# A change to a kernel

A Trainium2 kernel in raw Bass. Each change is traced through the code before it is run; then its result is given, and at the end why.

## The inputs

From the reference program:

~~~python
kernel_name = 'mk_rec_standalone_d1_rec_r8_ae1014'
_drawn_inputs = setup_inputs
def setup_inputs(seed: int=0):
    np.random.seed(seed)
    _w = jnp.asarray
    def _rec_inputs():
        import jax
        import jax.numpy as jnp
        _rk = jax.random.key(seed)
        r_x0 = -0.000520686 + 1.00062 * jax.random.normal(jax.random.fold_in(_rk, 1), (2048, 32, 32), jnp.float32)
        return r_x0
    r_x0 = _rec_inputs()
    def _L0_rec_setup():
        import jax, jax.numpy as jnp
        import numpy as np
        B, M, D = (256, 32, 32)
        H1, H2 = (128, 64)
        def _cin_layer(x0, x, kernel):
            m = x0.shape[1]
            h_prev = x.shape[1]
            W = kernel.reshape(m, h_prev, kernel.shape[1])
            return jnp.einsum('bmd,bhd,mho->bod', x0, x, W)
        key = jax.random.key(seed)
        ks = jax.random.split(key, 5)
        x0 = jax.random.normal(ks[0], (B, M, D), dtype=jnp.float32)
        k1 = jax.random.normal(ks[1], (M * M, M), dtype=jnp.float32) * 0.05
        k2 = jax.random.normal(ks[2], (M * M, H1), dtype=jnp.float32) * 0.05
        k3 = jax.random.normal(ks[3], (M * H1, H2), dtype=jnp.float32) * 0.05
        kf = jax.random.normal(ks[4], (M + H1 + H2, 1), dtype=jnp.float32) * 0.05
        return {'x0': x0, 'k1': k1, 'k2': k2, 'k3': k3, 'kf': kf}
    _L0_rec_all = _L0_rec_setup()
    _L0_rec_in = {k: v for k, v in _L0_rec_all.items() if k in ('k1', 'k2', 'k3', 'kf')}
    del _L0_rec_all
    return {'r_x0': r_x0, 'L0_rec_k1': _L0_rec_in['k1'], 'L0_rec_k2': _L0_rec_in['k2'], 'L0_rec_k3': _L0_rec_in['k3'], 'L0_rec_kf': _L0_rec_in['kf']}
def setup_inputs(seed=0):
    import zlib
    import numpy as np
    out = dict(_drawn_inputs(seed))
    spreads = {}
    factors = {}
    for name, (base, spread) in spreads.items():
        noise = np.random.default_rng([zlib.crc32(name.encode()), seed]).standard_normal(out[name].shape)
        drawn = base * np.exp(spread * noise) if base else spread * noise
        out[name] = jnp.asarray(drawn.astype(out[name].dtype))
    for name, factor in factors.items():
        out[name] = (out[name] * factor).astype(out[name].dtype)
    return out
~~~

## The kernel

This version passes the check below.

~~~python
from contextlib import ExitStack
import numpy as np
import concourse.bass as bass
from concourse import mybir
F32 = mybir.dt.float32
BF16 = mybir.dt.bfloat16
ALU = mybir.AluOpType
ACT = mybir.ActivationFunctionType
AX = mybir.AxisListType
B, M, D = 2048, 32, 32
H1, H2 = 128, 64
G = M
Q = 4
P = Q * M
CHUNK = 512
CHUNKS = 4
SLAB = CHUNKS * CHUNK
SLABS = B * D // SLAB
PAIR = SLAB // 2
BCH = CHUNK // D
WRAP = 2 * M
NBUF = 4
PARTS = 3
K3_PARTS = 2
ZERO, A, B_, C = (0, 0), (9, 2), (6, 6), (7, 8)
UV, UW, VW, WW = range(4)
TILES = 4
FIRST = {UV: (ZERO, A), UW: (ZERO, B_), VW: (A, C), WW: (B_, C)}
SECOND = {UW: (ZERO, C), VW: (A, B_)}
HALFWAY = slice((Q - 1) * M, P)
def index(pair, q, i):
    return tuple((i + first + step * q) % M for first, step in pair)
def rows_of_tables():
    orders = [[index(FIRST[t], q, i) for q in range(Q) for i in range(M)] for t in range(TILES)]
    rows = [[a * M + c for a, c in o] for o in orders] + [[c * M + a for a, c in o] for o in orders]
    return np.array(rows + [[(p % M) * (M + 1) for p in range(P)]])
def selections():
    pick = np.zeros((M, Q, M), np.float32)
    fold = np.zeros((Q, M, M), np.float32)
    home, fix = {}, np.zeros((P, 2, 2, P), np.float32)
    for q in range(Q):
        for i in range(M):
            for m in index((B_, C), q, i):
                pick[m, q, i] += 1
                fold[q, i, m] += 1
            for n, t in enumerate((UV, WW)):
                home[frozenset(index(FIRST[t], q, i))] = (n, q * M + i)
    for source, t in enumerate((UW, VW)):
        for q in range(Q):
            for i in range(M):
                n, row = home[frozenset(index(SECOND[t], q, i))]
                fix[q * M + i, n, source, row] += 1
    return (np.tile(pick.reshape(M, P), (CHUNKS, 1)),
            np.concatenate([fix.reshape(P, 4 * P), fold.reshape(P, M)], axis=1))
def last_of(kf3):
    kz = np.zeros((P, 3 * M), np.float32)
    kz[0:H2, M] = kz[H2:, M + 1] = kf3
    kz[:, 2 * M:] = np.tile(np.eye(M, dtype=np.float32), (Q, 1))
    return kz
def wait(engine, semaphore, value):
    if not isinstance(value, int) or value > 0:
        engine.wait_ge(semaphore, value)
def cin_kernel(nc, u_rows, v_rows, x_chunks, k1g, k2t, k3p, kz, kf, pick, fixes, out, t_tab):
    with ExitStack() as ctx:
        def sb(name, shape, dt=F32):
            return ctx.enter_context(nc.sbuf_tensor(name, shape, dt))
        def pb(name, shape):
            return ctx.enter_context(nc.psum_tensor(name, shape, F32))
        def sem(name):
            return ctx.enter_context(nc.semaphore(name))
        us = [sb(f"u_{n}", [P, SLAB]) for n in range(NBUF)]
        vs = [sb(f"v_{n}", [P, SLAB]) for n in range(NBUF)]
        xc = [sb(f"xc_{n}", [P, CHUNK]) for n in range(NBUF)]
        split = [sb(f"split_{p}", [P, PARTS, CHUNK], BF16) for p in range(2)]
        low = [sb(f"low_{p}", [P, CHUNK]) for p in range(2)]
        feat = [sb(f"feat_{p}", [P, SLAB]) for p in range(2)]
        prod = [sb(f"prod_{p}", [P, TILES, SLAB]) for p in range(2)]
        ysb = [sb(f"ysb_{p}", [P, CHUNK]) for p in range(2)]
        xy = [sb(f"xy_{p}", [P, CHUNK]) for p in range(2)]
        k3s = us[NBUF - 1][:].rearrange("p (k h) -> p k h", h=H1)
        k2s = vs[NBUF - 1][:, 0:M * G]
        kzs = sb("kzs", [P, 3 * M])
        vts = sb("vts", [P, H1])
        idle = sb("idle", [P, CHUNK], BF16)
        vk = sb("vk", [H1, M + 1])
        ts = sb("ts", [M + 1, M * G])
        k1s = sb("k1s", [P, 2 * TILES + 1, G])
        tl = sb("tl", [P, TILES, G])
        tr = sb("tr", [P, TILES, G])
        td = sb("td", [M, G])
        w = sb("w", [P, TILES, 2 * G])
        wf = sb("wf", [P, G])
        kf1 = sb("kf1", [P, 1])
        pick32 = sb("pick32", [P, P])
        picks = sb("picks", [P, P], BF16)
        fixs = sb("fixs", [P, 4 * P + M])
        ones = sb("ones", [P, CHUNKS])
        sums = sb("sums", [P, SLABS * BCH])
        result = sb("result", [CHUNKS, SLABS * BCH])
        acc = [[pb(f"acc_{p}_{h}", [P, CHUNK]) for h in range(2)] for p in range(2)]
        rot = pb("rot", [P, SLAB])
        vt_ps, v_ps = acc[0][1][:, 0:H1], acc[1][1][:, 0:M]
        t_ps = [acc[0][1][2 * M * n:2 * M * n + M + 1, :] for n in range(2)]
        fixes_ps = [acc[1][h][:, 0:2 * G].rearrange("p (n g) -> p n g", g=G) for h in range(2)]
        fold_ps = [acc[1][0][2 * M:3 * M, 2 * G:3 * G], acc[1][1][0:M, 2 * G:3 * G]]
        k2_in, kf2_in, kf1_in = (sem(n) for n in ("k2_in", "kf2_in", "kf1_in"))
        kz_in, k3_in = sem("kz_in"), [sem(f"k3_in{n}") for n in range(K3_PARTS)]
        pick_in, fix_in, k1_in = sem("pick_in"), sem("fix_in"), sem("k1_in")
        first_in = [sem(f"first_in{half}") for half in range(2)]
        uv_in = [sem(f"uv_in{n}") for n in range(NBUF)]
        xc_in = [sem(f"xc_in{n}") for n in range(NBUF)]
        feat_in = [sem(f"feat_in{p}") for p in range(2)]
        t_out, t_in, td_in, lin_in = (
            sem(n) for n in ("t_out", "t_in", "td_in", "lin_in"))
        stored = sem("stored")
        cleared, idle_ready, ones_ready = sem("cleared"), sem("idle_ready"), sem("ones_ready")
        vt_ready, vts_ready, v_done, v_ready = (sem(n) for n in ("vt_ready", "vts_ready", "v_done", "v_ready"))
        t_ready, ts_ready = sem("t_ready"), sem("ts_ready")
        w_ready = [sem(f"w_ready{h}") for h in range(2)]
        fix_ready = [sem(f"fix_ready{h}") for h in range(2)]
        fixed = [sem(f"fixed{h}") for h in range(2)]
        fold_ready = [sem(f"fold_ready{h}") for h in range(2)]
        wf_ready = [sem(f"wf_ready{h}") for h in range(2)]
        picks_ready = sem("picks_ready")
        high_ready, mid_ready = sem("high_ready"), sem("mid_ready")
        low_ready, split_ready = sem("low_ready"), sem("split_ready")
        first_split = sem("first_split")
        rot_ready = sem("rot_ready")
        uv_ready = sem("uv_ready")
        squares_ready = sem("squares_ready")
        products_ready = sem("products_ready")
        feat_ready = sem("feat_ready")
        acc_ready = sem("acc_ready")
        y_ready = sem("y_ready")
        xy_ready = sem("xy_ready")
        sums_ready = sem("sums_ready")
        logits_ready, result_ready = sem("logits_ready"), [sem(f"result_ready{n}") for n in range(2)]
        block = ctx.enter_context(nc.Block())
        def rows_of(x, s, rows, columns, first=0, width=None):
            return bass.AP(tensor=x.tensor, offset=s * (P * columns) + first,
                           ap=[[columns, rows], [1, width or columns]])
        def table(left, right, count=Q):
            (a, da), (c, dc) = left, right
            return bass.AP(tensor=t_tab.tensor, offset=(a * WRAP + c) * G,
                           ap=[[(da * WRAP + dc) * G, count], [(WRAP + 1) * G, M], [1, G]])
        def store_t(engine, copy):
            engine.dma_start(whole[copy * M:(copy + 1) * M, :].rearrange("p (copy n) -> p copy n", copy=2),
                             ts[0:M, :].rearrange("p (one n) -> p one n", one=1).to_broadcast([M, 2, M * G])
                             ).then_inc(t_out, 16)
        def pair(n):
            return slice(n * PAIR, (n + 1) * PAIR)
        def chunk(c):
            return slice(c * CHUNK, (c + 1) * CHUNK)
        def quad(c):
            return slice(c * M, (c + 1) * M)
        whole = t_tab.rearrange("p m g -> p (m g)")
        K3_COUNT = M // 2 // K3_PARTS
        LOGIT_PARTS = [(0, SLABS - 1), (SLABS - 1, SLABS)]
        @block.sync
        def _(sp):
            def load_xc(s, n):
                sp.dma_start(xc[n][:], rows_of(x_chunks, s, P, CHUNK)).then_inc(xc_in[n], 16)
            def load(s, n):
                sp.dma_start(us[n][:], rows_of(u_rows, s, P, SLAB)).then_inc(uv_in[n], 16)
                sp.dma_start(vs[n][:], rows_of(v_rows, s, P, SLAB)).then_inc(uv_in[n], 16)
            for n in range(K3_PARTS):
                ks = slice(n * K3_COUNT, (n + 1) * K3_COUNT)
                sp.dma_start(k3s[:, ks, :], k3p[:, ks, :]).then_inc(k3_in[n], 16)
            load_xc(0, 0)
            sp.dma_start(k2s, k2t).then_inc(k2_in, 16)
            load_xc(1, 1)
            sp.dma_start(k1s[:], k1g).then_inc(k1_in, 16)
            for half in (1, 0):
                for r, x in ((us, u_rows), (vs, v_rows)):
                    sp.dma_start(r[0][:, pair(half)], rows_of(x, 0, P, SLAB, half * PAIR, PAIR)
                                 ).then_inc(first_in[half], 16)
                if half == 1:
                    sp.dma_start(fixs[:], fixes).then_inc(fix_in, 16)
            load_xc(2, 2)
            load(1, 1)
            sp.wait_ge(t_out, 32)
            sp.dma_start(tl[:, UW, :], table(*FIRST[UW])).then_inc(t_in, 16)
            sp.dma_start(tr[:, UW, :], table(*FIRST[UW][::-1])).then_inc(t_in, 16)
            sp.dma_start(tl[:, WW, :], table(*FIRST[WW])).then_inc(t_in, 16)
            sp.dma_start(tr[:, WW, :], table(*FIRST[WW][::-1])).then_inc(t_in, 16)
            load(2, 2)
            load_xc(3, 3)
            load(3, 3)
            def fetch(s, n):
                if isinstance(s, int) and s < NBUF + 2:
                    sp.wait_ge(first_split, s - NBUF + 1)
                else:
                    sp.wait_ge(split_ready, s - NBUF - 1)
                load_xc(s, n)
                read = 4 * (s - NBUF + 1)
                sp.wait_ge(uv_ready, read)
                sp.wait_ge(products_ready, read)
                sp.wait_ge(feat_ready, s - NBUF + 1)
                load(s, n)
            for n in range(NBUF):
                fetch(NBUF + n, n)
            with sp.Fori(2, SLABS // NBUF) as it:
                for n in range(NBUF):
                    fetch(NBUF * it + n, n)
            for n, (s0, s1) in enumerate(LOGIT_PARTS):
                sp.wait_ge(result_ready[n], 1)
                sp.dma_start(bass.AP(tensor=out.tensor, offset=s0 * CHUNKS * BCH,
                                     ap=[[BCH, CHUNKS], [CHUNKS * BCH, s1 - s0], [1, BCH]]),
                             result[:, s0 * BCH:s1 * BCH].rearrange("c (s n) -> c s n", n=BCH)).then_inc(stored, 16)
            sp.wait_ge(stored, 32)
        @block.scalar
        def _(act):
            def square_w(s, p, n):
                nc.scalar.activation(prod[p][:, WW, pair(n)], rot[:, pair(n)], ACT.Square).then_inc(squares_ready, 1)
            def square_fields(s, p, n):
                wait(act, acc_ready, s - 1)
                nc.scalar.activation(feat[p][:], us[n][:], ACT.Square).then_inc(feat_ready, 1)
            def place_fields(s, p):
                fields = bass.AP(tensor=u_rows.tensor, offset=s * (P * SLAB), ap=[[SLAB, M], [1, SLAB]])
                act.wait_ge(feat_ready, s + 1)
                act.dma_start(feat[p][quad(1), :], fields).then_inc(feat_in[p], 16)
            def split_high(s, p, n):
                wait(act, rot_ready, s - 1)
                nc.scalar.activation(split[p][:, 0, :], xc[n][:], ACT.Copy).then_inc(high_ready, 1)
            def split_mid(s, p):
                act.wait_ge(low_ready, s + 1)
                nc.scalar.activation(split[p][:, 1, :], low[p][:], ACT.Copy).then_inc(mid_ready, 1)
            def take_y(s, p):
                act.wait_ge(acc_ready, s + 1)
                wait(act, xy_ready, s - 1)
                nc.scalar.activation(ysb[p][:], acc[p][1][:], ACT.Identity, bias=kf1[:]).then_inc(y_ready, 1)
            act.dma_start(kzs[:], kz).then_inc(kz_in, 16)
            act.dma_start(vk[:, M:M + 1], kf[M:M + H1, :]).then_inc(kf2_in, 16)
            act.dma_start(kf1[:], bass.AP(tensor=kf.tensor, offset=0, ap=[[0, CHUNKS], [1, M], [1, 1]])
                          ).then_inc(kf1_in, 16)
            act.dma_start(pick32[:], pick).then_inc(pick_in, 16)
            act.wait_ge(xc_in[0], 16)
            split_high(0, 0, 0)
            act.wait_ge(xc_in[1], 16)
            split_high(1, 1, 1)
            split_mid(0, 0)
            act.wait_ge(t_ready, 1)
            nc.scalar.copy(ts[:, CHUNK:], t_ps[1]).then_inc(ts_ready, 1)
            act.wait_ge(ts_ready, 2)
            store_t(act, 0)
            store_t(act, 1)
            split_mid(1, 1)
            act.wait_ge(rot_ready, 1)
            square_w(0, 0, 0)
            act.wait_ge(products_ready, 2)
            square_w(0, 0, 1)
            act.wait_ge(xc_in[2], 16)
            split_high(2, 0, 2)
            act.wait_ge(t_out, 32)
            act.dma_start(tl[:, VW, :], table(*FIRST[VW])).then_inc(t_in, 16)
            act.wait_ge(cleared, 2)
            act.dma_start(tr[0:HALFWAY.start, VW, :], table(*FIRST[VW][::-1], count=Q - 1)).then_inc(t_in, 16)
            act.dma_start(tl[:, UV, :], table(*FIRST[UV])).then_inc(t_in, 16)
            act.dma_start(tr[:, UV, :], table(*FIRST[UV][::-1])).then_inc(t_in, 16)
            act.wait_ge(cleared, 1)
            act.dma_start(wf[quad(1), :], ts[M:M + 1, :]).then_inc(lin_in, 16)
            for half in range(2):
                act.wait_ge(first_in[half], 32)
            split_mid(2, 0)
            square_fields(0, 0, 0)
            place_fields(0, 0)
            act.wait_ge(kf1_in, 16)
            def step(it, n):
                s = NBUF * it + n
                p, q = n % 2, (n + 1) % 2
                if not isinstance(s, int) or s >= 1:
                    take_y(s - 1, q)
                if not isinstance(s, int) or s + 1 < SLABS:
                    act.wait_ge(rot_ready, s + 2)
                    wait(act, acc_ready, s)
                    square_w(s + 1, q, 0)
                    m, turn = (n + 1) % NBUF, it + (n + 1) // NBUF
                    wait(act, uv_in[m], 32 * turn + (32 if m else 0))
                    if not isinstance(s, int) or 1 <= s < SLABS - 2:
                        after = (n + 2) % NBUF
                        act.wait_ge(xc_in[after], 16 * (it + (n + 2) // NBUF + 1))
                        split_high(s + 2, p, after)
                    square_fields(s + 1, q, m)
                    act.wait_ge(products_ready, 4 * (s + 1) + 2)
                    square_w(s + 1, q, 1)
                    place_fields(s + 1, q)
                    if not isinstance(s, int) or 1 <= s < SLABS - 2:
                        split_mid(s + 2, p)
            for n in range(NBUF):
                step(0, n)
            with act.Fori(1, SLABS // NBUF - 1) as it:
                for n in range(NBUF):
                    step(it, n)
            for n in range(NBUF):
                step(SLABS // NBUF - 1, n)
            take_y(SLABS - 1, (SLABS - 1) % 2)
            s0, s1 = LOGIT_PARTS[0]
            act.wait_ge(logits_ready, 1)
            nc.scalar.copy(result[:, s0 * BCH:s1 * BCH], rot[0:CHUNKS, s0 * BCH:s1 * BCH]).then_inc(result_ready[0], 1)
        @block.gpsimd
        def _(pool):
            def multiply_uv(p, n, half):
                nc.gpsimd.tensor_tensor(prod[p][:, UV, pair(half)], us[n][:, pair(half)], vs[n][:, pair(half)],
                                        ALU.mult).then_inc(uv_ready, 2)
            def split_rest(s, p, n):
                pool.wait_ge(high_ready, s + 1)
                nc.gpsimd.tensor_tensor(low[p][:], xc[n][:], split[p][:, 0, :], ALU.subtract).then_inc(low_ready, 1)
                pool.wait_ge(mid_ready, s + 1)
                nc.gpsimd.tensor_tensor(split[p][:, 2, :], low[p][:], split[p][:, 1, :], ALU.subtract
                                        ).then_inc(split_ready, 1)
            def add_tables(h, left, right):
                nc.gpsimd.tensor_tensor(w[:, :, h * G:(h + 1) * G], left, right, ALU.add).then_inc(w_ready[h], 1)
            pool.wait_ge(k1_in, 16)
            add_tables(0, k1s[:, 0:TILES, :], k1s[:, TILES:2 * TILES, :])
            pool.wait_ge(first_in[1], 32)
            multiply_uv(0, 0, 1)
            pool.wait_ge(first_in[0], 32)
            multiply_uv(0, 0, 0)
            pool.wait_ge(t_out, 32)
            pool.dma_start(td[:], bass.AP(tensor=t_tab.tensor, offset=0,
                                          ap=[[(WRAP + 1) * G, M], [1, G]])).then_inc(td_in, 16)
            split_rest(2, 0, 2)
            pool.wait_ge(t_in, 16 * 8)
            add_tables(1, tl[:], tr[:])
            def step(it, n):
                s = NBUF * it + n
                if isinstance(s, int) and s + 1 == SLABS:
                    return
                m, turn = (n + 1) % NBUF, it + (n + 1) // NBUF
                wait(pool, uv_in[m], 32 * turn + (32 if m else 0))
                wait(pool, acc_ready, s)
                for half in range(2):
                    multiply_uv((n + 1) % 2, m, half)
                if not isinstance(s, int) or 1 <= s < SLABS - 2:
                    split_rest(s + 2, n % 2, (n + 2) % NBUF)
            for n in range(NBUF):
                step(0, n)
            with pool.Fori(1, SLABS // NBUF - 1) as it:
                for n in range(NBUF):
                    step(it, n)
            for n in range(NBUF):
                step(SLABS // NBUF - 1, n)
        @block.vector
        def _(dve):
            nc.vector.memset(idle[:], 0.0).then_inc(idle_ready, 1)
            nc.vector.memset(wf[:], 0.0).then_inc(cleared, 1)
            nc.vector.memset(tr[HALFWAY, VW, :], 0.0).then_inc(cleared, 1)
            nc.vector.memset(ones[:], 0.0).then_inc(ones_ready, 1)
            dve.wait_ge(ones_ready, 1)
            for c in range(CHUNKS):
                nc.vector.memset(ones[quad(c), c:c + 1], 1.0).then_inc(ones_ready, 1)
            dve.wait_ge(vt_ready, 1)
            nc.vector.tensor_copy(vts[:], vt_ps).then_inc(vts_ready, 1)
            dve.wait_ge(v_done, 1)
            nc.vector.tensor_copy(vk[:, 0:M], v_ps).then_inc(v_ready, 1)
            def split_low(s):
                dve.wait_ge(high_ready, s + 1)
                nc.vector.tensor_tensor(low[s][:], xc[s][:], split[s][:, 0, :], ALU.subtract).then_inc(low_ready, 1)
            def split_last(s):
                dve.wait_ge(mid_ready, s + 1)
                nc.vector.tensor_tensor(split[s][:, 2, :], low[s][:], split[s][:, 1, :], ALU.subtract
                                        ).then_inc(first_split, 1)
            def columns(h):
                return slice(h * G, (h + 1) * G)
            def subtract_fixes(h):
                dve.wait_ge(fix_ready[h], 2)
                for n, t in enumerate((UV, WW)):
                    nc.vector.tensor_tensor(w[:, t, columns(h)], w[:, t, columns(h)], fixes_ps[h][:, n, :],
                                            ALU.subtract).then_inc(fixed[h], 1)
                dve.wait_ge(fixed[h], 2)
                nc.vector.tensor_scalar(w[:, WW, columns(h)], w[:, WW, columns(h)], 0.5, None, ALU.mult
                                        ).then_inc(fixed[h], 1)
            def fold_squares(h, rows, given):
                dve.wait_ge(fold_ready[h], 1)
                nc.vector.tensor_tensor(wf[rows, :], given, fold_ps[h], ALU.subtract).then_inc(wf_ready[h], 1)
            def multiply_w(s, p, n, halves=(1, 0)):
                for half in halves:
                    if isinstance(s, int) and s == 0:
                        dve.wait_ge(first_in[half], 32)
                    if half == 0:
                        dve.wait_ge(squares_ready, 2 * s + 1)
                    for t, r in ((UW, us), (VW, vs)):
                        nc.vector.tensor_tensor(prod[p][:, t, pair(half)], rot[:, pair(half)], r[n][:, pair(half)],
                                                ALU.mult).then_inc(products_ready, 1)
            def multiply_xy(s, p):
                dve.wait_ge(y_ready, s + 1)
                wait(dve, sums_ready, s - 1)
                nc.vector.tensor_tensor(xy[p][:], acc[p][0][:], ysb[p][:], ALU.mult).then_inc(xy_ready, 1)
                dve.wait_ge(xy_ready, s + 1)
                nc.vector.tensor_reduce(sums[:, bass.ds(s * BCH, BCH)], xy[p][:].rearrange("p (b d) -> p b d", d=D),
                                        AX.X, ALU.add).then_inc(sums_ready, 1)
            dve.wait_ge(pick_in, 16)
            nc.vector.tensor_copy(picks[:], pick32[:]).then_inc(picks_ready, 1)
            split_low(0)
            dve.wait_ge(t_ready, 1)
            nc.vector.tensor_copy(ts[:, 0:CHUNK], t_ps[0]).then_inc(ts_ready, 1)
            split_last(0)
            split_low(1)
            dve.wait_ge(rot_ready, 1)
            multiply_w(0, 0, 0, (1,))
            subtract_fixes(0)
            fold_squares(0, quad(2), k1s[quad(2), 2 * TILES, :])
            multiply_w(0, 0, 0, (0,))
            split_last(1)
            dve.wait_ge(rot_ready, 2)
            dve.wait_ge(uv_in[1], 32)
            multiply_w(1, 1, 1, (1,))
            subtract_fixes(1)
            dve.wait_ge(td_in, 16)
            fold_squares(1, quad(0), td[:])
            multiply_w(1, 1, 1, (0,))
            def step(it, n):
                s = NBUF * it + n
                p, q = n % 2, (n + 1) % 2
                if not isinstance(s, int) or s >= 1:
                    multiply_xy(s - 1, q)
                if not isinstance(s, int) or 1 <= s < SLABS - 1:
                    dve.wait_ge(rot_ready, s + 2)
                    m, turn = (n + 1) % NBUF, it + (n + 1) // NBUF
                    wait(dve, uv_in[m], 32 * turn + (32 if m else 0))
                    multiply_w(s + 1, q, m)
            for n in range(NBUF):
                step(0, n)
            with dve.Fori(1, SLABS // NBUF - 1) as it:
                for n in range(NBUF):
                    step(it, n)
            for n in range(NBUF):
                step(SLABS // NBUF - 1, n)
            multiply_xy(SLABS - 1, (SLABS - 1) % 2)
            s0, s1 = LOGIT_PARTS[1]
            dve.wait_ge(logits_ready, 2)
            nc.vector.tensor_copy(result[:, s0 * BCH:s1 * BCH], rot[0:CHUNKS, CHUNK:CHUNK + (s1 - s0) * BCH]
                                  ).then_inc(result_ready[1], 1)
        @block.tensor
        def _(pe):
            def rotate(p):
                for part in range(PARTS):
                    for c in range(CHUNKS):
                        mm = nc.tensor.matmul(rot[:, chunk(c)], picks[quad(c), :], split[p][quad(c), part, :],
                                              start=(part == 0), stop=(part == PARTS - 1))
                mm.then_inc(rot_ready, 1)
            def contract(s, h, p, tiles, first, count=None):
                for t in tiles:
                    if t == UV:
                        pe.wait_ge(uv_ready, 4 * s + 4)
                    elif t == WW:
                        pe.wait_ge(squares_ready, 2 * s + 2)
                    else:
                        pe.wait_ge(products_ready, 4 * s + (3 if t == UW else 4))
                    if h == 1 and t == VW and count is not None:
                        pe.wait_ge(feat_ready, s + 1)
                        pe.wait_ge(feat_in[p], count)
                    for c in range(CHUNKS):
                        nc.tensor.matmul(acc[p][h][quad(c), :], w[:, t, h * G:(h + 1) * G], prod[p][:, t, chunk(c)],
                                         start=(t == first), stop=False, skip_group_check=True)
            def features(p):
                for h, rows in ((0, slice(2 * M, 4 * M)), (1, slice(0, 2 * M))):
                    for c in range(CHUNKS):
                        mm = nc.tensor.matmul(acc[p][h][quad(c), :], wf[rows, :], feat[p][rows, chunk(c)], start=False,
                                              stop=True, skip_group_check=True)
                mm.then_inc(acc_ready, 1)
            def fixes_of(h):
                for n in range(2):
                    for source, t in enumerate((UW, VW)):
                        at = (2 * n + source) * P
                        mm = nc.tensor.matmul(fixes_ps[h][:, n, :], fixs[:, at:at + P], w[:, t, h * G:(h + 1) * G],
                                              start=(source == 0), stop=(source == 1))
                    mm.then_inc(fix_ready[h], 1)
            def fold(h):
                pe.wait_ge(fixed[h], 3)
                nc.tensor.matmul(fold_ps[h], fixs[:, 4 * P:], w[:, WW, h * G:(h + 1) * G], start=True, stop=True
                                 ).then_inc(fold_ready[h], 1)
            def logits(n):
                s0, s1 = LOGIT_PARTS[n]
                nc.tensor.matmul(rot[0:CHUNKS, n * CHUNK:n * CHUNK + (s1 - s0) * BCH], ones[:],
                                 sums[:, s0 * BCH:s1 * BCH], start=True, stop=True).then_inc(logits_ready, 1)
            def keep_clock_up(bank, times):
                with pe.Fori(0, times):
                    for _ in range(4):
                        nc.tensor.matmul(bank[:], idle[:, 0:P], idle[:], start=True, stop=True)
            pe.wait_ge(idle_ready, 1)
            keep_clock_up(acc[0][0], 2)
            pe.wait_ge(kz_in, 16)
            for n in range(K3_PARTS):
                pe.wait_ge(k3_in[n], 16)
                for j in range(K3_COUNT):
                    k = n * K3_COUNT + j
                    mm = nc.tensor.matmul(vt_ps[quad(k % Q), :], kzs[:, M - 2 * k:2 * M - 2 * k], k3s[:, k, :],
                                          start=(k < Q), stop=(k >= M // 2 - Q), skip_group_check=True)
                if n == 0:
                    keep_clock_up(acc[0][0], 1)
            mm.then_inc(vt_ready, 1)
            pe.wait_ge(vts_ready, 1)
            nc.tensor.matmul(v_ps, vts[:], kzs[:, 2 * M:], start=True, stop=True).then_inc(v_done, 1)
            pe.wait_ge(v_ready, 1)
            pe.wait_ge(kf2_in, 16)
            pe.wait_ge(k2_in, 16)
            for n in range(2):
                mm = nc.tensor.matmul(t_ps[n], vk[:], k2s[:, n * CHUNK:(n + 1) * CHUNK], start=True, stop=True)
            mm.then_inc(t_ready, 1)
            pe.wait_ge(picks_ready, 1)
            pe.wait_ge(first_split, 1)
            rotate(0)
            pe.wait_ge(w_ready[0], 1)
            pe.wait_ge(fix_in, 16)
            fixes_of(0)
            pe.wait_ge(ts_ready, 2)
            keep_clock_up(acc[0][1], 2)
            fold(0)
            contract(0, 0, 0, (WW, UV), WW)
            pe.wait_ge(first_split, 2)
            pe.wait_ge(products_ready, 4)
            rotate(1)
            contract(0, 0, 0, (UW, VW), WW)
            pe.wait_ge(w_ready[1], 1)
            fixes_of(1)
            contract(0, 1, 0, (UW, VW), UW)
            fold(1)
            contract(0, 1, 0, (UV, WW), UW)
            pe.wait_ge(feat_ready, 1)
            pe.wait_ge(feat_in[0], 16)
            for h in range(2):
                pe.wait_ge(wf_ready[h], 1)
            pe.wait_ge(lin_in, 16)
            features(0)
            def step(it, n):
                s = NBUF * it + n
                p = n % 2
                if not isinstance(s, int) or s + 1 < SLABS:
                    pe.wait_ge(split_ready, s)
                    pe.wait_ge(products_ready, 4 * s + 4)
                    pe.wait_ge(squares_ready, 2 * s + 2)
                    rotate((n + 1) % 2)
                wait(pe, xy_ready, s - 1)
                for h in range(2):
                    contract(s, h, p, (UV, WW, UW, VW), UV, 32 * it + 16 * (n // 2 + 1))
                features(p)
            for n in range(1, NBUF):
                step(0, n)
            with pe.Fori(1, SLABS // NBUF - 1) as it:
                for n in range(NBUF):
                    step(it, n)
            for n in range(NBUF):
                step(SLABS // NBUF - 1, n)
            pe.wait_ge(ones_ready, 1 + CHUNKS)
            pe.wait_ge(sums_ready, SLABS - 1)
            logits(0)
            pe.wait_ge(sums_ready, SLABS)
            logits(1)
def kernel(r_x0, L0_rec_k1, L0_rec_k2, L0_rec_k3, L0_rec_kf):
    import concourse.bacc as bacc
    from concourse.bass_utils import run_bass_kernel_spmd
    x = np.asarray(r_x0).transpose(1, 0, 2).reshape(M, SLABS, SLAB).transpose(1, 0, 2)
    pick, fixes = selections()
    k1g = np.asarray(L0_rec_k1)[rows_of_tables()]
    k1g[TILES + VW, HALFWAY] = 0
    def shifted(shift):
        first, step = shift
        return np.ascontiguousarray(x[:, [(i + first + step * q) % M for q in range(Q) for i in range(M)]])
    arrays = {
        "u_rows": shifted(ZERO),
        "v_rows": shifted(A),
        "x_chunks": np.ascontiguousarray(x.reshape(SLABS, M, CHUNKS, CHUNK).transpose(0, 2, 1, 3)),
        "k1g": np.ascontiguousarray(k1g.transpose(1, 0, 2)),
        "k2t": np.ascontiguousarray(np.asarray(L0_rec_k2).T),
        "k3p": np.ascontiguousarray(np.asarray(L0_rec_k3).reshape(M // 2, 2, H1, H2).transpose(1, 3, 0, 2)
                                    ).reshape(P, M // 2, H1),
        "kz": last_of(np.asarray(L0_rec_kf)[M + H1:, 0]),
        "kf": np.ascontiguousarray(L0_rec_kf),
        "pick": pick,
        "fixes": fixes,
    }
    nc = bacc.Bacc("TRN2", target_bir_lowering=False, num_devices=1)
    ins = [nc.dram_tensor(n, a.shape, mybir.dt.from_np(a.dtype), kind="ExternalInput").ap()
           for n, a in arrays.items()]
    out = nc.dram_tensor("logit", (B, 1), F32, kind="ExternalOutput").ap()
    t_tab = nc.dram_tensor("t_tab", (WRAP, WRAP, G), F32, kind="Internal").ap()
    cin_kernel(nc, *ins, out, t_tab)
    return run_bass_kernel_spmd(nc, [arrays], core_ids=[0]).results[0]["logit"]
~~~

## The check

Each version is built for the chip and then run in the instruction-level simulator with its race detector on. The run must end, and the outputs must be finite and agree with the reference within bounds. A version can fail by a data race, a semaphore race, a deadlock, NaN or inf, wrong values, a read of memory that it has not written, or a refusal by the build. The simulator fills memory that was never written with NaN and refuses most reads of bytes that still belong to an earlier tile.

## Change 1, to the kernel above

~~~diff
--- before.py
+++ after.py
@@ -75,7 +75,7 @@
         low = [sb(f"low_{p}", [P, CHUNK]) for p in range(2)]
         feat = [sb(f"feat_{p}", [P, SLAB]) for p in range(2)]
         prod = [sb(f"prod_{p}", [P, TILES, SLAB]) for p in range(2)]
-        ysb = [sb(f"ysb_{p}", [P, CHUNK]) for p in range(2)]
+        x1sb = [sb(f"x1sb_{p}", [P, CHUNK]) for p in range(2)]
         xy = [sb(f"xy_{p}", [P, CHUNK]) for p in range(2)]
         k3s = us[NBUF - 1][:].rearrange("p (k h) -> p k h", h=H1)
         k2s = vs[NBUF - 1][:, 0:M * G]
@@ -87,7 +87,7 @@
         k1s = sb("k1s", [P, 2 * TILES + 1, G])
         tl = sb("tl", [P, TILES, G])
         tr = sb("tr", [P, TILES, G])
-        td = sb("td", [M, G])
+        td = sb("td", [P, G])
         w = sb("w", [P, TILES, 2 * G])
         wf = sb("wf", [P, G])
         kf1 = sb("kf1", [P, 1])
@@ -102,14 +102,13 @@
         vt_ps, v_ps = acc[0][1][:, 0:H1], acc[1][1][:, 0:M]
         t_ps = [acc[0][1][2 * M * n:2 * M * n + M + 1, :] for n in range(2)]
         fixes_ps = [acc[1][h][:, 0:2 * G].rearrange("p (n g) -> p n g", g=G) for h in range(2)]
-        fold_ps = [acc[1][0][2 * M:3 * M, 2 * G:3 * G], acc[1][1][0:M, 2 * G:3 * G]]
+        fold_ps = [acc[1][0][0:M, 2 * G:3 * G], acc[1][1][M:2 * M, 2 * G:3 * G]]
         k2_in, kf2_in, kf1_in = (sem(n) for n in ("k2_in", "kf2_in", "kf1_in"))
         kz_in, k3_in = sem("kz_in"), [sem(f"k3_in{n}") for n in range(K3_PARTS)]
         pick_in, fix_in, k1_in = sem("pick_in"), sem("fix_in"), sem("k1_in")
         first_in = [sem(f"first_in{half}") for half in range(2)]
         uv_in = [sem(f"uv_in{n}") for n in range(NBUF)]
         xc_in = [sem(f"xc_in{n}") for n in range(NBUF)]
-        feat_in = [sem(f"feat_in{p}") for p in range(2)]
         t_out, t_in, td_in, lin_in = (
             sem(n) for n in ("t_out", "t_in", "td_in", "lin_in"))
         stored = sem("stored")
@@ -131,7 +130,8 @@
         products_ready = sem("products_ready")
         feat_ready = sem("feat_ready")
         acc_ready = sem("acc_ready")
-        y_ready = sem("y_ready")
+        x1_done = sem("x1_done")
+        x1_ready = sem("x1_ready")
         xy_ready = sem("xy_ready")
         sums_ready = sem("sums_ready")
         logits_ready, result_ready = sem("logits_ready"), [sem(f"result_ready{n}") for n in range(2)]
@@ -187,21 +187,19 @@
             load_xc(3, 3)
             load(3, 3)
             def fetch(s, n):
-                if isinstance(s, int) and s < NBUF + 2:
-                    sp.wait_ge(first_split, s - NBUF + 1)
-                else:
-                    sp.wait_ge(split_ready, s - NBUF - 1)
-                load_xc(s, n)
-                read = 4 * (s - NBUF + 1)
-                sp.wait_ge(uv_ready, read)
-                sp.wait_ge(products_ready, read)
-                sp.wait_ge(feat_ready, s - NBUF + 1)
+                sp.wait_ge(acc_ready, s - NBUF + 1)
                 load(s, n)
+                if not isinstance(s, int) or s + 1 < SLABS:
+                    load_xc(s + 1, (n + 1) % NBUF)
+            sp.wait_ge(first_split, 1)
+            load_xc(NBUF, 0)
             for n in range(NBUF):
                 fetch(NBUF + n, n)
-            with sp.Fori(2, SLABS // NBUF) as it:
+            with sp.Fori(2, SLABS // NBUF - 1) as it:
                 for n in range(NBUF):
                     fetch(NBUF * it + n, n)
+            for n in range(NBUF):
+                fetch(SLABS - NBUF + n, n)
             for n, (s0, s1) in enumerate(LOGIT_PARTS):
                 sp.wait_ge(result_ready[n], 1)
                 sp.dma_start(bass.AP(tensor=out.tensor, offset=s0 * CHUNKS * BCH,
@@ -215,20 +213,16 @@
             def square_fields(s, p, n):
                 wait(act, acc_ready, s - 1)
                 nc.scalar.activation(feat[p][:], us[n][:], ACT.Square).then_inc(feat_ready, 1)
-            def place_fields(s, p):
-                fields = bass.AP(tensor=u_rows.tensor, offset=s * (P * SLAB), ap=[[SLAB, M], [1, SLAB]])
-                act.wait_ge(feat_ready, s + 1)
-                act.dma_start(feat[p][quad(1), :], fields).then_inc(feat_in[p], 16)
             def split_high(s, p, n):
                 wait(act, rot_ready, s - 1)
                 nc.scalar.activation(split[p][:, 0, :], xc[n][:], ACT.Copy).then_inc(high_ready, 1)
             def split_mid(s, p):
                 act.wait_ge(low_ready, s + 1)
                 nc.scalar.activation(split[p][:, 1, :], low[p][:], ACT.Copy).then_inc(mid_ready, 1)
-            def take_y(s, p):
-                act.wait_ge(acc_ready, s + 1)
+            def take_x1(s, p):
+                act.wait_ge(x1_done, s + 1)
                 wait(act, xy_ready, s - 1)
-                nc.scalar.activation(ysb[p][:], acc[p][1][:], ACT.Identity, bias=kf1[:]).then_inc(y_ready, 1)
+                nc.scalar.copy(x1sb[p][:], acc[p][0][:]).then_inc(x1_ready, 1)
             act.dma_start(kzs[:], kz).then_inc(kz_in, 16)
             act.dma_start(vk[:, M:M + 1], kf[M:M + H1, :]).then_inc(kf2_in, 16)
             act.dma_start(kf1[:], bass.AP(tensor=kf.tensor, offset=0, ap=[[0, CHUNKS], [1, M], [1, 1]])
@@ -258,18 +252,16 @@
             act.dma_start(tl[:, UV, :], table(*FIRST[UV])).then_inc(t_in, 16)
             act.dma_start(tr[:, UV, :], table(*FIRST[UV][::-1])).then_inc(t_in, 16)
             act.wait_ge(cleared, 1)
-            act.dma_start(wf[quad(1), :], ts[M:M + 1, :]).then_inc(lin_in, 16)
+            act.dma_start(wf[quad(2), :], ts[M:M + 1, :]).then_inc(lin_in, 16)
             for half in range(2):
                 act.wait_ge(first_in[half], 32)
             split_mid(2, 0)
             square_fields(0, 0, 0)
-            place_fields(0, 0)
-            act.wait_ge(kf1_in, 16)
             def step(it, n):
                 s = NBUF * it + n
                 p, q = n % 2, (n + 1) % 2
                 if not isinstance(s, int) or s >= 1:
-                    take_y(s - 1, q)
+                    take_x1(s - 1, q)
                 if not isinstance(s, int) or s + 1 < SLABS:
                     act.wait_ge(rot_ready, s + 2)
                     wait(act, acc_ready, s)
@@ -283,7 +275,6 @@
                     square_fields(s + 1, q, m)
                     act.wait_ge(products_ready, 4 * (s + 1) + 2)
                     square_w(s + 1, q, 1)
-                    place_fields(s + 1, q)
                     if not isinstance(s, int) or 1 <= s < SLABS - 2:
                         split_mid(s + 2, p)
             for n in range(NBUF):
@@ -293,7 +284,7 @@
                     step(it, n)
             for n in range(NBUF):
                 step(SLABS // NBUF - 1, n)
-            take_y(SLABS - 1, (SLABS - 1) % 2)
+            take_x1(SLABS - 1, (SLABS - 1) % 2)
             s0, s1 = LOGIT_PARTS[0]
             act.wait_ge(logits_ready, 1)
             nc.scalar.copy(result[:, s0 * BCH:s1 * BCH], rot[0:CHUNKS, s0 * BCH:s1 * BCH]).then_inc(result_ready[0], 1)
@@ -317,7 +308,7 @@
             pool.wait_ge(first_in[0], 32)
             multiply_uv(0, 0, 0)
             pool.wait_ge(t_out, 32)
-            pool.dma_start(td[:], bass.AP(tensor=t_tab.tensor, offset=0,
+            pool.dma_start(td[quad(1), :], bass.AP(tensor=t_tab.tensor, offset=0,
                                           ap=[[(WRAP + 1) * G, M], [1, G]])).then_inc(td_in, 16)
             split_rest(2, 0, 2)
             pool.wait_ge(t_in, 16 * 8)
@@ -383,9 +374,11 @@
                         nc.vector.tensor_tensor(prod[p][:, t, pair(half)], rot[:, pair(half)], r[n][:, pair(half)],
                                                 ALU.mult).then_inc(products_ready, 1)
             def multiply_xy(s, p):
-                dve.wait_ge(y_ready, s + 1)
+                dve.wait_ge(x1_ready, s + 1)
+                dve.wait_ge(acc_ready, s + 1)
                 wait(dve, sums_ready, s - 1)
-                nc.vector.tensor_tensor(xy[p][:], acc[p][0][:], ysb[p][:], ALU.mult).then_inc(xy_ready, 1)
+                nc.vector.scalar_tensor_tensor(xy[p][:], acc[p][1][:], kf1[:], x1sb[p][:], ALU.add, ALU.mult
+                                               ).then_inc(xy_ready, 1)
                 dve.wait_ge(xy_ready, s + 1)
                 nc.vector.tensor_reduce(sums[:, bass.ds(s * BCH, BCH)], xy[p][:].rearrange("p (b d) -> p b d", d=D),
                                         AX.X, ALU.add).then_inc(sums_ready, 1)
@@ -399,7 +392,7 @@
             dve.wait_ge(rot_ready, 1)
             multiply_w(0, 0, 0, (1,))
             subtract_fixes(0)
-            fold_squares(0, quad(2), k1s[quad(2), 2 * TILES, :])
+            fold_squares(0, quad(0), k1s[quad(0), 2 * TILES, :])
             multiply_w(0, 0, 0, (0,))
             split_last(1)
             dve.wait_ge(rot_ready, 2)
@@ -407,8 +400,9 @@
             multiply_w(1, 1, 1, (1,))
             subtract_fixes(1)
             dve.wait_ge(td_in, 16)
-            fold_squares(1, quad(0), td[:])
+            fold_squares(1, quad(1), td[quad(1), :])
             multiply_w(1, 1, 1, (0,))
+            dve.wait_ge(kf1_in, 16)
             def step(it, n):
                 s = NBUF * it + n
                 p, q = n % 2, (n + 1) % 2
@@ -439,7 +433,7 @@
                         mm = nc.tensor.matmul(rot[:, chunk(c)], picks[quad(c), :], split[p][quad(c), part, :],
                                               start=(part == 0), stop=(part == PARTS - 1))
                 mm.then_inc(rot_ready, 1)
-            def contract(s, h, p, tiles, first, count=None):
+            def contract(s, h, p, tiles, first):
                 for t in tiles:
                     if t == UV:
                         pe.wait_ge(uv_ready, 4 * s + 4)
@@ -447,18 +441,23 @@
                         pe.wait_ge(squares_ready, 2 * s + 2)
                     else:
                         pe.wait_ge(products_ready, 4 * s + (3 if t == UW else 4))
-                    if h == 1 and t == VW and count is not None:
-                        pe.wait_ge(feat_ready, s + 1)
-                        pe.wait_ge(feat_in[p], count)
                     for c in range(CHUNKS):
-                        nc.tensor.matmul(acc[p][h][quad(c), :], w[:, t, h * G:(h + 1) * G], prod[p][:, t, chunk(c)],
-                                         start=(t == first), stop=False, skip_group_check=True)
-            def features(p):
-                for h, rows in ((0, slice(2 * M, 4 * M)), (1, slice(0, 2 * M))):
-                    for c in range(CHUNKS):
-                        mm = nc.tensor.matmul(acc[p][h][quad(c), :], wf[rows, :], feat[p][rows, chunk(c)], start=False,
-                                              stop=True, skip_group_check=True)
-                mm.then_inc(acc_ready, 1)
+                        mm = nc.tensor.matmul(acc[p][h][quad(c), :], w[:, t, h * G:(h + 1) * G], prod[p][:, t, chunk(c)],
+                                              start=(t == first), stop=(first is None and t == tiles[-1]),
+                                              skip_group_check=True)
+                return mm
+            def feature(h, p, group, source, opens, closes):
+                for c in range(CHUNKS):
+                    mm = nc.tensor.matmul(acc[p][h][quad(c), :], wf[quad(group), :], source[quad(group), chunk(c)],
+                                          start=opens, stop=closes, skip_group_check=True)
+                return mm
+            def features(p, n):
+                feature(0, p, 0, feat[p], False, True).then_inc(x1_done, 1)
+                feature(1, p, 1, feat[p], False, False)
+                feature(1, 1 - p, 2, us[n + 1], True, False)
+                feature(1, p, 2, us[n], False, True).then_inc(acc_ready, 1)
+                feature(0, 1 - p, 0, feat[1 - p], True, False)
+                feature(1, 1 - p, 1, feat[1 - p], False, False)
             def fixes_of(h):
                 for n in range(2):
                     for source, t in enumerate((UW, VW)):
@@ -517,12 +516,11 @@
             contract(0, 1, 0, (UW, VW), UW)
             fold(1)
             contract(0, 1, 0, (UV, WW), UW)
-            pe.wait_ge(feat_ready, 1)
-            pe.wait_ge(feat_in[0], 16)
             for h in range(2):
                 pe.wait_ge(wf_ready[h], 1)
             pe.wait_ge(lin_in, 16)
-            features(0)
+            pe.wait_ge(feat_ready, 2)
+            features(0, 0)
             def step(it, n):
                 s = NBUF * it + n
                 p = n % 2
@@ -532,9 +530,17 @@
                     pe.wait_ge(squares_ready, 2 * s + 2)
                     rotate((n + 1) % 2)
                 wait(pe, xy_ready, s - 1)
-                for h in range(2):
-                    contract(s, h, p, (UV, WW, UW, VW), UV, 32 * it + 16 * (n // 2 + 1))
-                features(p)
+                tiles = (UV, WW, UW, VW)
+                if n % 2 == 1:
+                    contract(s, 0, p, tiles, None).then_inc(x1_done, 1)
+                    contract(s, 1, p, tiles, None).then_inc(acc_ready, 1)
+                    return
+                contract(s, 0, p, tiles, UV)
+                contract(s, 1, p, tiles[:-1], UV)
+                pe.wait_ge(feat_ready, s + 2)
+                pe.wait_ge(xy_ready, s)
+                contract(s, 1, p, tiles[-1:], UV)
+                features(p, n)
             for n in range(1, NBUF):
                 step(0, n)
             with pe.Fori(1, SLABS // NBUF - 1) as it:
~~~

### Trace

1. The hunks, in order.
- `ysb` becomes `x1sb`, same shape; `td` grows to `[P, G]`.
- `fold_ps` moves to partitions 0:32 of `acc[1][0]` and 32:64 of `acc[1][1]`.
- `feat_in` goes; `y_ready` becomes `x1_done` and `x1_ready`.
- `fetch` waits on `acc_ready` alone, and loads `xc` one slab ahead.
- `place_fields` goes; `take_x1` copies `acc[p][0]` after `x1_done`.
- The linear row lands in `wf[quad(2)]`; the `kf1_in` wait moves to VectorE.
- `td` is filled and read on `quad(1)`; folds write `wf` quads 0 and 1.
- `multiply_xy` becomes a `scalar_tensor_tensor` on `acc[p][1]`, `kf1`, `x1sb`.
- `contract` returns its last matmul; `features(p, n)` runs six groups of K=32 matmuls covering slabs s and s+1; odd steps skip it.

2. Values of `wf` and `feat`. In `us`, `ZERO` gives row `(i + 0) % M` in every quad, so each quad holds the 32 fields and each quad of `feat` their squares. `wf[quad(0)]` is `k1s[quad(0), 2 * TILES, :]` minus fold 0; that table row is `(p % M) * (M + 1)`, equal in all quads. `wf[quad(1)]` is `td[quad(1)]`, written by the pool DMA under `td_in`, minus fold 1. `wf[quad(2)]` meets raw `us[n][quad(2)]`. All three terms match the old ones, and `(acc1 + kf1) * x1` equals the old product.

3. `wf` writers. The DMA into quad 2 follows `act.wait_ge(cleared, 1)`. The fold into quad 0 is on VectorE after the memset, with waits on `fix_ready` and `fold_ready` and many instructions between. TensorE reads after `wf_ready[h]` and `lin_in`. Ordered.

4. Accumulation flags. Even s from 2 on: `contract(s, 0, p, tiles, UV)` opens, `feature(0, p, 0, …)` closes and raises `x1_done`. For the odd slab, `feature(1, 1 - p, 2, us[n + 1], True, False)` opens `acc[1][1]`, `feature(0, 1 - p, 0, …, True, False)` opens `acc[1][0]`, and `contract(…, None)` never starts again and stops on VW. Each group has one start per quad. `x1_done` and `acc_ready` each rise once per slab: s+1 after slab s.

5. Are the early writes into `acc[1]` safe from readers? At s = 0, `acc[1][h]` holds `fixes_ps` and `fold_ps`; `wf_ready[h]` comes after both reads on VectorE. At s = 2, `pe.wait_ge(xy_ready, s)` needs 2, so `multiply_xy(1)` has read `acc[1][1]`, and it had waited `x1_ready >= 2`, the copy of `acc[1][0]`. At s = 30 the same wait needs 30. Closed by that line.

6. Is `us[n + 1]` loaded? `pe.wait_ge(feat_ready, s + 2)` follows `square_fields(s + 1)`, which follows the `uv_in[m]` wait on ScalarE. At s = 0 this is `uv_in[1] >= 32`. Loaded.

7. Deadlock? TensorE in step 2 waits `feat_ready >= 4`, from ScalarE step 2. That step needs `x1_done >= 2`, `acc_ready >= 2`, `rot_ready >= 4` (issued at the head of TensorE step 2), `xc_in[0] >= 32` (loaded after `first_split >= 1`) and `uv_in[3] >= 32`. All are met. For s = 0, `feat_ready >= 2` needs `rot_ready >= 2`, `uv_in[1]` and no `acc_ready`. At s = 4, ScalarE needs `uv_in[1] >= 64`, from `fetch(5)` at `acc_ready >= 2`, and `xc` slab 6, from the same fetch. At s = 30, slab 31 comes from `fetch(31)` at `acc_ready >= 28`. No cycle.

8. Reloads on the sync queue. `fetch(4, 0)` waits `acc_ready >= 1` and overwrites `us[0]`, `vs[0]`, `xc[1]`. The increment sits on the last matmul reading `us[0]`, after waits on `uv_ready`, `products_ready` and `feat_ready`. `xc[1]` was read by `split_high(1)` and `split_low(1)`, both before `first_split >= 2`, waited before `rotate(1)`. `fetch(5, 1)` waits 2: `us[1]` was read by TensorE in `features(0, 0)`, earlier than step 1's last matmul; the Trainium skill, PSUM page, states that matmuls start and complete in program order. `xc[2]` is covered by `split_ready >= 1` in step 1. `fetch(30, 2)` loads `xc` slab 31 over slab 27 at `acc_ready >= 27`; step 26 waited `split_ready >= 26`, the split of slab 27. Each `xc_in` semaphore has one transfer in flight.

9. `feat[q]` overwrite. `square_fields(s + 1, q, m)` waits `acc_ready >= s`. The suspicion: `features` reads `feat[1 - p]` in two groups issued after the `acc_ready` increment. `feat[1]` of slab 1 is read after `acc_ready` reaches 1. It is next written by `square_fields(3)`, which waits `acc_ready >= 2`, raised at the end of step 1, after those reads. `feat[0]` of slab 0 is rewritten by `square_fields(2)` at `acc_ready >= 1`, after its two reads. Both hold.

10. `x1sb[p]` rewrite: `wait(act, xy_ready, s - 1)` covers the read for slab s-2. `take_x1(0)` reads bank `acc[0][0]` while TensorE writes only the other three banks; it is rewritten in step 2 after `xy_ready >= 1`. For odd slabs, `acc[1][0]` is read while TensorE writes `acc[1][1]`. No shared bank.

11. Operands. The new VectorE instruction has one PSUM tensor, and `kf1`, `x1sb` start at partition 0; `dve.wait_ge(kf1_in, 16)` precedes the first step. The folds take one SBUF and one PSUM input on matching quads.

12. Row tiles and banks. The feature matmuls now have K = 32 at row positions 0, 32, 64. The Trainium skill, PSUM page, warns that two TensorE writes from different row tiles of one tiling mode into one bank and quadrant collide, and that software must synchronise them; distinct row groups can run concurrently. The sequence in `features(0, 0)`:
- row 0 into `acc[0][0]`;
- row 32 into `acc[0][1]`;
- row 64 into `acc[1][1]`;
- row 64 into `acc[0][1]`;
- row 0 into `acc[1][0]`;
- row 32 into `acc[1][1]`.

Bank `acc[0][1]` takes row 32, then row 64, with no semaphore between. Bank `acc[1][1]` takes row 64, then row 32, likewise. The old code gave each bank one row tile.

13. Does the interleaving close it? Between the row-32 writes to `acc[0][1]` quad c and the row-64 writes to the same quad stand four row-64 matmuls on the same array tiles (64, 32c). The second row-64 matmul at column c needs its own weights loaded into the tile that the previous one occupies, so it follows that one, which ends after the row-32 group by program order. For `acc[1][1]`, the row-64 write at quad c is followed on its tile by the `acc[0][1]` write, then the row-0 group, then row 32; tile (32, 32c) is free, so its start is held only by in-order issue behind the second row-64 group, which itself starts after the first row-64 matmul leaves the tile. The ordering thus rests on tile reuse, not on a wait. Whether the detector credits that, the Trainium skill does not say.

14. Weighing. Semaphore counts, reloads, values and waits all close on printed lines. The one open access is the pair of different row tiles writing `acc[p][1]` and `acc[1 - p][1]` without a semaphore. What separates them is `feature(1, 1 - p, 2, us[n + 1], True, False)` and `feature(1, p, 2, us[n], False, True)`, which reuse the row-64 tiles in turn. The forecast is a pass, with a PSUM bank conflict as the main alternative.

Verdict before the run: it passes the check (chance of passing: 62 in 100).

### Result

The version failed with a data race.

~~~text
PsumBankConflict: PSUM bank conflict (core 0): PE WRITE(acc_0_1) and the earlier PE WRITE(acc_0_1) both use PSUM bank 1, partitions 0-31, and nothing orders them: the earlier instruction is PE instruction #110 and engine PE is only synchronized with PE instructions through #97. PSUM collision: two Tensor Engine matmuls from different row tiles (stationary operands at SBUF partitions 32 and 64, tiling mode 32x32) write the same PSUM bank quadrant (partitions 0-31 and 0-31) without ordering. The PE array runs different row tiles of one tiling mode concurrently; on trn2 this is NRT error 1004 (PSUM_COLLISION) at 4 or more fp32 columns per matmul and silently wrong sums at 1-2 columns.
Prior Instruction I-995 :  PE Matmult out=[dt.float32@acc_0_1_set:[[512, 32], [1, 512]]] in=[dt.float32@feat_0_set+65536:[[2048, 32], [1, 512]], dt.float32@wf_set+1024:[[32, 32], [1, 32]]] start_tensor_calc=False stop_tensor_calc=False tile_size=(32, 32) tile_position=(32, 0) 
Current Instruction I-1003 :  PE Matmult out=[dt.float32@acc_0_1_set:[[512, 32], [1, 512]]] in=[dt.float32@u_0_set+131072:[[2048, 32], [1, 512]], dt.float32@wf_set+2048:[[32, 32], [1, 32]]] start_tensor_calc=False stop_tensor_calc=True tile_size=(32, 32) tile_position=(64, 0) 
~~~

## Trying a fix

Steps 12 and 13 name this fault: I-995 and I-1003 are the row-32 and row-64 `feature` writes into `acc_0_1`, and tile reuse orders nothing for PE #110, synchronised only through #97. `acc[1][1]` has the mirrored slip; both linear groups need row 32.

~~~diff
--- before.py
+++ after.py
@@ -91,4 +91,5 @@
         w = sb("w", [P, TILES, 2 * G])
         wf = sb("wf", [P, G])
+        wl = sb("wl", [P, G])
         kf1 = sb("kf1", [P, 1])
         pick32 = sb("pick32", [P, P])
@@ -253,5 +254,5 @@
             act.dma_start(tr[:, UV, :], table(*FIRST[UV][::-1])).then_inc(t_in, 16)
             act.wait_ge(cleared, 1)
-            act.dma_start(wf[quad(2), :], ts[M:M + 1, :]).then_inc(lin_in, 16)
+            act.dma_start(wl[quad(1), :], ts[M:M + 1, :]).then_inc(lin_in, 16)
             for half in range(2):
                 act.wait_ge(first_in[half], 32)
@@ -447,16 +448,16 @@
                                               skip_group_check=True)
                 return mm
-            def feature(h, p, group, source, opens, closes):
+            def feature(h, p, weights, source, opens, closes):
                 for c in range(CHUNKS):
-                    mm = nc.tensor.matmul(acc[p][h][quad(c), :], wf[quad(group), :], source[quad(group), chunk(c)],
+                    mm = nc.tensor.matmul(acc[p][h][quad(c), :], weights[quad(h), :], source[quad(h), chunk(c)],
                                           start=opens, stop=closes, skip_group_check=True)
                 return mm
             def features(p, n):
-                feature(0, p, 0, feat[p], False, True).then_inc(x1_done, 1)
-                feature(1, p, 1, feat[p], False, False)
-                feature(1, 1 - p, 2, us[n + 1], True, False)
-                feature(1, p, 2, us[n], False, True).then_inc(acc_ready, 1)
-                feature(0, 1 - p, 0, feat[1 - p], True, False)
-                feature(1, 1 - p, 1, feat[1 - p], False, False)
+                feature(0, p, wf, feat[p], False, True).then_inc(x1_done, 1)
+                feature(1, p, wf, feat[p], False, False)
+                feature(1, 1 - p, wl, us[n + 1], True, False)
+                feature(1, p, wl, us[n], False, True).then_inc(acc_ready, 1)
+                feature(0, 1 - p, wf, feat[1 - p], True, False)
+                feature(1, 1 - p, wf, feat[1 - p], False, False)
             def fixes_of(h):
                 for n in range(2):
~~~

Every feature write into `acc[.][0]` now uses row tile 0 and every one into `acc[.][1]` row tile 32, so queue order suffices. `us` holds the same fields in each quad, and `wl[quad(1)]` is filled under `lin_in`, so the values stay. `wl` adds 128 bytes per partition. Counts and flags do not change. The remaining risk is a fault hidden behind the first, chiefly in the early openings of `acc[1]`; a pass is likely. Chance of passing: 87 in 100.

The patched version passed the check.

The run confirms that one row tile per bank for the feature writes satisfies the check; the patched version was not run on a chip. The patch cures both pairs and adds no wait. Placing `wl` on quad 1 is a choice: the linear groups did not "need row 32", since the square groups could have moved instead. "PE #110, synchronised only through #97" misreads the message: #110 is the earlier instruction, I-995, and #97 is where engine PE's synchronisation ends.

## Why change 1 failed

The Trainium skill, PSUM page, decides the case: two matmuls from different row tiles of one tiling mode must not write one bank and quadrant at the same time, and software has to order them. It reports error 1004 for such collisions on trn2.

Before the change, `features` took `slice(2 * M, 4 * M)` for h = 0 and `slice(0, 2 * M)` for h = 1, so its writes reached each bank from a single row tile.

The trace in hindsight. Step 12 listed both pairs correctly. Step 13 then argued them away: the second row-64 matmul "needs its own weights loaded into the tile that the previous one occupies, so it follows that one".

That was assumed without checking. The Trainium skill's TensorE page lets a weight load go ahead into the background buffer and lets one matmul's drain overlap the next one's fill. Step 13 conceded that "the ordering thus rests on tile reuse, not on a wait", while the rule cited in step 12 asks software for synchronisation and `features` has no `wait_ge` between its six calls. That was enough to forecast a failure.

Step 14 wrongly treated two matmul lines as what "separates them". Step 10's "only the other three banks" omits `rot`, which `rotate` also writes, without effect on the result.

To carry over. When a change splits a matmul along K into pieces on separate row tiles, such as K = 32 pieces, list the tiling mode and the operand start partition of every matmul writing each PSUM bank and quadrant. Either keep those of one tiling mode on one row tile, where queue order is enough, or put a semaphore wait or an explicit drain between writes from different row tiles of one tiling mode; matmuls issued in between do not count as either.
